# A change to a kernel

A Trainium2 kernel in raw Bass. Each change is traced through the code before it is run; then its result is given, and at the end why.

## The inputs

The reference program's inputs, by name, type and shape:

~~~text
x: float32 [4, 256, 256]
ctx_512: float32 [4, 256, 64]
g_xattn: float32 [1]
g_ffn: float32 [1]
L0_xattn_W: float32 [1, 128]
L0_xattn_b: float32 [1]
L0_ffn_w_router: float32 [256, 32]
L0_ffn_corr_bias: float32 [32]
L0_ffn_gate_w: float32 [32, 256, 176]
L0_ffn_up_w: float32 [32, 256, 176]
L0_ffn_down_w: float32 [32, 176, 256]
L0_ffn_sh_gate_w: float32 [256, 352]
L0_ffn_sh_up_w: float32 [256, 352]
L0_ffn_sh_down_w: float32 [352, 256]
~~~

## The kernel

This version passes the check below. Parts that the changes do not touch are left out, as marked.

~~~python
from contextlib import ExitStack
import concourse.bass as bass
from concourse import mybir
F32 = mybir.dt.float32
BF16 = mybir.dt.bfloat16
I32 = mybir.dt.int32
ALU = mybir.AluOpType
ACT = mybir.ActivationFunctionType
X = mybir.AxisListType.X
P = 128
P_ASEM = 0.6
EPS = 1e-5
TOPK = 6
GROUPS = 8
TOPK_GROUPS = 4
ROUND = 16
XRING = 4
YRING = ROUND
SUMS = 3
ABSENT = -3.0e38
CHOSEN = 3.0e38
BARRED = -1.0e30
def gated_xattn_moe(nc, x, ctx, g_xattn, g_ffn, w_adj, b_adj, w_router, corr_bias, gate_w, up_w, down_w,
                    sh_gate_w, sh_up_w, sh_down_w, out):
    B, N, H = x.shape
    D = ctx.shape[2]
    E, _, M = gate_w.shape
    T = B * N
    J = T // P
    HALVES = N // P
    K = H // P
    I = 2
    MI = M // I
    MS = sh_gate_w.shape[1]
    CHUNKS = [slice(c, min(c + P, MS)) for c in range(0, MS, P)]
    C = len(CHUNKS)
    PER = E // GROUPS
    PAIRS = T * TOPK
    TILES = (PAIRS - E) // P + E
    ROUNDS = -(-TILES // ROUND)
    LEAST = -(-PAIRS // (P * ROUND)) - 1
    ROW = H + E + 1
    REGION = P + T
    GROUP = J // B
    JH = J // 2
    BATCH = E // 8
    EARLY = ROUND + ROUND // 2
    SEGS = 3
    LAG = 2
    GUARDS = 4
    INTO = [s % SUMS for s in range(ROUND - 1)] + [1]
    LEFT = sorted(range(SUMS), key=lambda i: max(s for s in range(ROUND) if INTO[s] == i))
    PLACED = [range(0, GROUP), range(GROUP, JH), range(JH, J)]
    with ExitStack() as stack:
        def sb(name, shape, dt=F32):
            return stack.enter_context(nc.sbuf_tensor(name, shape, dt))
        def bank(name):
            return stack.enter_context(nc.psum_tensor(name, [P, 512], F32))
        def sem(name):
            return stack.enter_context(nc.semaphore(name))
        rows_dram = nc.dram_tensor("rows_dram", [E * REGION + P, ROW], F32, kind="Internal").ap()
        zero_dram = nc.dram_tensor("zero_dram", [P, ROW], F32, kind="Internal").ap()
        sums_dram = [nc.dram_tensor(f"sum{i}_dram", [T + P, H], F32, kind="Internal").ap() for i in range(SUMS)]
        wgu = sb("wgu", [P, E, 2, K, M])
        wd = sb("wd", [MI, E, I, H])
        sgate = sb("sgate", [P, K, MS])
        sup = sb("sup", [P, K, MS])
        sdown = sb("sdown", [P, C, H])
        xs = sb("xs", [P, J, H])
        rows = sb("rows", [P, J, ROW])
        xn = rows[:, :, 0:H]
        comb = rows[:, :, H:H + E]
        xnT = sb("xnT", [P, K, T])
        ctxT = xnT[0:D, 0, :]
        xg = sb("xg", [P, XRING, ROW])
        ident = sb("ident", [P, P])
        before = sb("before", [P, P], BF16)
        ones = sb("ones", [P, P], BF16)
        region = sb("region", [P, E])
        expert = sb("expert", [P, E])
        iota_i = sb("iota_i", [P, E], I32)
        part_f = sb("part_f", [P, 1])
        back_f = sb("back_f", [P, 1])
        zeros = sb("zeros", [P, ROW])
        dump_f = sb("dump_f", [P, 1])
        half_f = sb("half_f", [P, 1])
# ... lines 87 to 123 left out
        need = sb("need", [P, 2])
        limit = sb("limit", [P, 1])
        begin = sb("begin", [P, 1])
        tile_of = sb("tile_of", [P, 2])
        tiles = sb("tiles", [2, P], I32)
        low = sb("low", [P, P])
        high = sb("high", [P, P])
        round_at = sb("round_at", [1, ROUNDS - 2])
        round_is = sb("round_is", [1, ROUNDS - 2])
        last_f = sb("last_f", [1, 1])
        last_i = sb("last_i", [1, 1], I32)
        idx = sb("idx", [P, YRING], I32)
        wt = sb("wt", [P, YRING])
        sgate_flat = sgate[:, :, :].rearrange("p k m -> p (k m)")
        sg = sgate_flat[:, 0:2 * M].rearrange("p (a m) -> p a m", a=2)
        h = sgate_flat[:, 2 * M:4 * M].rearrange("p (a m) -> p a m", a=2)
        hT = sup[:, :, :].rearrange("p k m -> p (k m)")[:, 0:4 * P].rearrange("p (a k t) -> p a k t", a=2, k=2)
        xT = sdown[:, :, :].rearrange("p i c -> p (i c)")[:, 0:4 * P].rearrange("p (s k t) -> p s k t", s=2, k=K)
        y = ([xnT[:, k, s * H:(s + 1) * H] for k in range(K) for s in range(T // H)]
             + [w[:, :, :].rearrange("p j e -> p (j e)")[:, 0:H] for w in (scores, chosen, key, mark)]
             + [rows[:, j, 0:H] for j in range(4)])
        ON_ROWS = YRING - 4
        late = wgu[:, E - BATCH:E, :, :, :].rearrange("p e g k m -> p (e g k m)")
        sh = late[:, 0:2 * C * GROUP * P].rearrange("p (a c t) -> p a c t", a=2, c=C)
        work = late[:, 2 * C * GROUP * P:2 * C * GROUP * P + 4 * H].rearrange("p (a c) -> p a c", a=4)
        ctx_sb = work[:, 0:2, :].rearrange("p a (b d) -> p (a b) d", d=D)
        sig = work
        sfc = comb
        pair = chosen[:, :, :].rearrange("p j e -> p (j e)").rearrange("p (a b) -> p a b", a=4)
        sums = [wgu[:, i * 4:i * 4 + 3, :, :, :].rearrange("p e g k m -> p (e g k m)")[:, 0:J * H].rearrange("p (j c) -> p j c", c=H)
                for i in range(SUMS)]
        pX = [bank(f"pX{i}") for i in range(2)]
        pG = [bank(f"pG{i}") for i in range(2)]
        pH = [bank(f"pH{i}") for i in range(2)]
        pY = [bank(f"pY{i}") for i in range(2)]
        sj_banks = [pG[0], pG[1], pY[0], pY[1]]
        si_bank, warm_bank = pH[0], pH[1]
        pos_banks = [pY[0], pH[0], pH[1]]
        count_bank = pH[1][:, 4 * E:6 * E]
        tiles_bank, limit_bank = pH[0][0:2, 0:P], pH[0][:, P:2 * P]
        s_xin = [sem(f"s_xin{b}") for b in range(B)]
        s_ctx, s_wadj, s_gates, s_cb, s_wr, s_shw = (sem(n) for n in
            ("s_ctx", "s_wadj", "s_gates", "s_cb", "s_wr", "s_shw"))
        s_expw = [sem(f"s_expw{i}") for i in range(8)]
        s_ready = sem("s_ready")
        s_const, s_clear, s_zero = sem("s_const"), sem("s_clear"), sem("s_zero")
        s_guard = [sem(f"s_guard{i}") for i in range(GUARDS)]
        s_dve, s_pool, s_table = sem("s_dve"), sem("s_pool"), sem("s_table")
        s_tanh, s_ctxT, s_ctxTc, s_wide, s_sj, s_sib = (sem(n) for n in
            ("s_tanh", "s_ctxT", "s_ctxTc", "s_wide", "s_sj", "s_sib"))
        s_var, s_rstd, s_sig, s_x1 = sem("s_var"), sem("s_rstd"), sem("s_sig"), sem("s_x1")
        s_xn, s_xnT, s_xnTc, s_logit, s_score = (sem(n) for n in ("s_xn", "s_xnT", "s_xnTc", "s_logit", "s_score"))
        s_chosen, s_pos, s_slot, s_tile_of, s_tableT, s_tiles = (sem(n) for n in
            ("s_chosen", "s_pos", "s_slot", "s_tile_of", "s_tableT", "s_tiles"))
        s_scat, s_rest, s_phase = sem("s_scat"), sem("s_rest"), sem("s_phase")
        s_shg, s_shs, s_shh, s_shy, s_shyc = (sem(n) for n in ("s_shg", "s_shs", "s_shh", "s_shy", "s_shyc"))
        s_gu, s_silu, s_h, s_hT, s_hTc, s_y, s_yc = (sem(n) for n in
            ("s_gu", "s_silu", "s_h", "s_hT", "s_hTc", "s_y", "s_yc"))
        s_xT, s_xTc, s_taken = sem("s_xT"), sem("s_xTc"), sem("s_taken")
        s_go, s_passed = sem("s_go"), sem("s_passed")
        s_load = [sem(f"s_load{i}") for i in range(XRING)]
        s_add = [sem(f"s_add{i}") for i in range(YRING)]
        s_sums = [[sem(f"s_sum{i}_{b}") for b in range(B)] for i in range(SUMS)]
        s_fin, s_out = sem("s_fin"), sem("s_out")
        x_rows = x.rearrange("b (h p) c -> p (b h) c", p=P)
        out_rows = out.rearrange("b (h p) c -> p (b h) c", p=P)
        block = stack.enter_context(nc.Block())
        def load_last(eng):
            return eng.value_load(last_i[0:1, 0:1], min_val=LEAST - 1, max_val=ROUNDS - 2) + 1
        def load(eng, t, s, free=True, all_placed=False):
            v = eng.value_load(tiles[1:2, bass.ds(t, 1)], min_val=0, max_val=4 * (E * REGION - P) + 3)
            at = v >> 2
            if not all_placed:
                eng.wait_ge(s_phase, (v & 3) + 1)
                eng.sem_inc(s_passed, 1)
            if free:
                eng.wait_ge(s_xT, t - (XRING - 1))
                eng.sem_inc(s_passed, 1)
                eng.wait_ge(s_taken, t - (XRING - 1))
                eng.sem_inc(s_passed, 1)
            eng.dma_start(xg[:, s % XRING, :], rows_dram[bass.ds(at, P), :]).then_inc(s_load[s % XRING], 16)
        @block.sync
        def _(sp):
            def weights_there(i):
                sp.wait_ge(s_expw[i], 48)
                sp.sem_inc(s_ready, BATCH)
            sp.dma_start(ctx_sb, ctx.rearrange("b (h p) d -> p (b h) d", p=P)).then_inc(s_ctx, 16)
            for b in range(B):
                sp.dma_start(xs[:, b * HALVES:(b + 1) * HALVES, :],
                             x_rows[:, b * HALVES:(b + 1) * HALVES, :]).then_inc(s_xin[b], 16)
            sp.dma_start(gates[:, 0:1], g_xattn.partition_broadcast(P)).then_inc(s_gates, 16)
            sp.dma_start(gates[:, 1:2], g_ffn.partition_broadcast(P)).then_inc(s_gates, 16)
            sp.dma_start(badj[:, :], b_adj.partition_broadcast(P)).then_inc(s_gates, 16)
            sp.dma_start(cb[:, :], corr_bias.partition_broadcast(P)).then_inc(s_cb, 16)
            sp.dma_start(wr[:, :, :], w_router.rearrange("(p k) e -> p k e", k=K)).then_inc(s_wr, 16)
            sp.dma_start(sgate[:, :, :], sh_gate_w.rearrange("(p k) m -> p k m", k=K)).then_inc(s_shw, 16)
            sp.dma_start(sup[:, :, :], sh_up_w.rearrange("(p k) m -> p k m", k=K)).then_inc(s_shw, 16)
            for i, c in enumerate(CHUNKS):
                sp.dma_start(sdown[0:c.stop - c.start, i, :], sh_down_w[c, :]).then_inc(s_shw, 16)
            sp.sem_inc(s_phase, 1)
            for i in range(8):
                es = slice(i * BATCH, (i + 1) * BATCH)
                sp.dma_start(wd[:, es, :, :].rearrange("p e i c -> p e (i c)"),
                             down_w[es].rearrange("e (p i) c -> p e (i c)", i=I)).then_inc(s_expw[i], 16)
                if i == 7:
                    sp.wait_ge(s_x1, J)
                    sp.wait_ge(s_shy, J)
                for g, w in enumerate((gate_w, up_w)):
                    sp.dma_start(wgu[:, es, g, :, :].rearrange("p e k m -> p e (k m)"),
                                 w[es].rearrange("e (p k) m -> p e (k m)", k=K)).then_inc(s_expw[i], 16)
                if i >= LAG:
                    weights_there(i - LAG)
            for i in range(8 - LAG, 8):
                weights_there(i)
            sp.wait_ge(s_rest, 16 * (J - JH) * TOPK)
            sp.sem_inc(s_phase, 1)
            sp.wait_ge(s_zero, 16)
            guards = rows_dram[0:E * REGION, :].rearrange("(e q) c -> e (q c)", q=REGION)[:, 0:P * ROW]
            for i in range(GUARDS):
                es = slice(i * E // GUARDS, (i + 1) * E // GUARDS)
                if i >= 2:
                    sp.wait_ge(s_guard[i - 2], 16)
                sp.dma_start(guards[es].rearrange("e (a n) -> e a n", a=16),
                             zero_dram.rearrange("q c -> (q c)").rearrange("(a n) -> a n", a=16).unsqueeze(0)
                             .to_broadcast([E // GUARDS, 16, P * ROW // 16])).then_inc(s_guard[i], 16)
            for i in range(GUARDS - 2, GUARDS):
                sp.wait_ge(s_guard[i], 16)
            sp.sem_inc(s_phase, 1)
            sp.wait_ge(s_tiles, 1)
            last = load_last(sp)
            for t in range(EARLY, 2 * ROUND):
                load(sp, t, t % ROUND, all_placed=True)
            with sp.Fori(2, ROUNDS) as i:
                with sp.If(i < last + 1):
                    for s in range(ROUND):
                        load(sp, i * ROUND + s, s, all_placed=True)
            sp.wait_ge(s_gu, last * ROUND + ROUND)
            sp.sem_inc(s_passed, 1)
            for i in LEFT:
                for s in [s for s in range(ROUND) if INTO[s] == i]:
                    sp.wait_ge(s_add[s], (last + 1) * 16)
                    sp.sem_inc(s_passed, 1)
                for b in range(B):
                    js = slice(b * HALVES, (b + 1) * HALVES)
# ... lines 268 to 275 left out
        def _(pool):
            made = [0]
            def chain(ins):
                made[0] += 1
                ins.then_inc(s_pool, 1)
                pool.wait_ge(s_pool, made[0])
            def number(to, pattern, base, channel):
                n = pattern[0][1]
                chain(pool.iota(iota_i[0:to.shape[0], 0:n], pattern=pattern, base=base, channel_multiplier=channel))
                chain(pool.tensor_copy(to, iota_i[0:to.shape[0], 0:n]))
            chain(pool.memset(ident[:, :], 0.0))
            pool.affine_select(out=ident[:, :], in_=ident[:, :], compare_op=ALU.not_equal, fill=1.0,
                               base=0, pattern=[[-1, P]], channel_multiplier=1).then_inc(s_const, 1)
            pool.memset(power[:, :], -0.5)
            pool.memset(ones[:, :], 1.0)
            chain(pool.memset(before[:, :], 0.0))
            pool.affine_select(out=before[:, :], in_=before[:, :], compare_op=ALU.is_ge, fill=1.0,
                               base=0, pattern=[[-1, P]], channel_multiplier=1).then_inc(s_const, 1)
            number(part_f[:, :], [[0, 1]], 0, 1)
            number(back_f[:, :], [[0, 1]], P - 1, -1)
            number(dump_f[:, :], [[0, 1]], T, 1)
            number(region[:, :], [[REGION, E]], P + 1, 0)
            number(expert[:, :], [[1, E]], 0, 0)
            number(round_at[:, :], [[ROUND, ROUNDS - 2]], 2 * ROUND, 0)
            chain(pool.memset(zeros[:, :], 0.0))
            pool.iota(rows[:, :, H + E:ROW].bitcast(I32).rearrange("p j o -> p (j o)"), pattern=[[P, J]], base=0,
                      channel_multiplier=1).then_inc(s_const, 1)
            pool.wait_ge(s_var, 1)
            pool.tensor_tensor(out=rstd[:, :], in0=rstd[:, :], in1=power[:, :], op=ALU.pow).then_inc(s_rstd, 1)
            def second_rstd(b):
                g = slice(b * GROUP, (b + 1) * GROUP)
                pool.wait_ge(s_var, b + 2)
                pool.tensor_tensor(out=rstd2[:, g], in0=rstd2[:, g], in1=power[:, g], op=ALU.pow).then_inc(s_rstd, 1)
            for b in range(2):
                second_rstd(b)
            for i in range(SUMS):
                pool.dma_start(sums_dram[i].rearrange("(j p) c -> p j c", p=P),
                               zeros[:, 0:H].unsqueeze(1).to_broadcast([P, J + 1, H])).then_inc(s_clear, 16)
            pool.dma_start(zero_dram, zeros[:, :]).then_inc(s_zero, 16)
            def place(j, k):
                done = s_scat if j < JH else s_rest
                pool.indirect_dma_start(rows_dram[:, :], bass.IndirectOffsetOnAxis(ap=row_i[:, j, k:k + 1], axis=0),
                                        rows[:, j, :], None).then_inc(done, 16)
            def add(t, s, i):
                if isinstance(t, int) and t < SUMS:
                    pool.wait_ge(s_clear, 16 * SUMS)
                else:
                    prior = [n for n in range(-ROUND, s) if INTO[n % ROUND] == INTO[s]][-1]
                    pool.wait_ge(s_add[prior % ROUND], 16 * i + (16 if prior >= 0 else 0))
                pool.wait_ge(s_yc, t + 1)
                pool.sem_inc(s_go, 1)
                pool.indirect_dma_start(sums_dram[INTO[s]][:, :], bass.IndirectOffsetOnAxis(ap=idx[:, s:s + 1], axis=0),
                                        y[s], None, compute_op=ALU.add).then_inc(s_add[s], 16)
            for j in range(JH):
                pool.wait_ge(s_slot, 1 + [j in js for js in PLACED].index(True))
                for k in range(TOPK):
                    place(j, k)
                    if j == 0 and k in (0, 2):
                        second_rstd(2 + k // 2)
            pool.wait_ge(s_slot, 3)
            for j in range(JH, J):
                for k in range(TOPK):
                    place(j, k)
            for t in range(ROUND):
                add(t, t, 0)
            last = load_last(pool)
            with pool.Fori(1, ROUNDS) as i:
                with pool.If(i < last + 1):
                    for s in range(ROUND):
                        add(i * ROUND + s, s, i)
        @block.scalar
        def _(act):
            for c in range(2):
                act.dma_start(wij[:, c:c + 1], w_adj[:, c * D:(c + 1) * D].rearrange("o d -> d o")).then_inc(s_wadj, 16)
            act.wait_ge(s_wadj, 32)
            nc.scalar.activation(tg[0:D, :], wij[:, :], ACT.Silu).then_inc(s_table, 1)
            act.wait_ge(s_table, 1)
            for c in range(2):
                act.wait_ge(s_ctxT, c + 1)
                nc.scalar.activation(ctxT[:, c * 512:(c + 1) * 512], pX[c][0:D, :], ACT.Copy).then_inc(s_ctxTc, 1)
            act.wait_ge(s_gates, 48)
            nc.scalar.activation(tg[:, :], gates[:, :], ACT.Tanh).then_inc(s_tanh, 1)
            act.wait_ge(s_sib, 1)
            def sigmoid(j):
                nc.scalar.activation(xs[:, j, :], xs[:, j, :], ACT.Identity, scale=xa[:, j:j + 1],
                                     bias=xc[:, j:j + 1]).then_inc(s_sig, 1)
                if j % HALVES == 0:
                    act.wait_ge(s_sj, j // HALVES + 2)
                if j >= 4:
                    act.wait_ge(s_x1, j - 3)
                nc.scalar.activation(sig[:, j % 4, :], sj_banks[j // HALVES][:, 0:N], ACT.Tanh,
                                     bias=sib[:, j:j + 1], scale=0.5).then_inc(s_sig, 1)
            def copy_xnT(b):
                for j in range(b * GROUP, (b + 1) * GROUP):
                    act.wait_ge(s_xnT, j + 1)
                    nc.scalar.activation(xnT[:, :, j * P:(j + 1) * P],
                                         pX[j % 2][:, 0:K * P].rearrange("p (k t) -> p k t", k=K),
                                         ACT.Copy).then_inc(s_xnTc, 1)
            def score(b):
                act.wait_ge(s_logit, b + 1)
                nc.scalar.activation(scores[:, b * GROUP:(b + 1) * GROUP, :].rearrange("p j e -> p (j e)"),
                                     pH[b % 2][:, 0:GROUP * E], ACT.Tanh, scale=0.5).then_inc(s_score, 1)
            def shared_silu(u):
                b, c = u // C, u % C
                m = CHUNKS[c].stop - CHUNKS[c].start
                act.wait_ge(s_shg, u + 1)
                if b >= 2:
                    act.wait_ge(s_shy, (b - 1) * GROUP)
                nc.scalar.activation(sh[0:m, b % 2, c, :], pG[u % 2][0:m, 0:GROUP * P], ACT.Silu).then_inc(s_shs, 1)
            for j in range(4):
# ... lines 386 to 402 left out
            for u in range(5, 12):
                shared_silu(u)
            def copy_xT(t, par):
                act.wait_ge(s_xT, t + 1)
                nc.scalar.activation(xT[:, par, :, :].rearrange("p k t -> p (k t)"), pX[par][:, 0:K * P],
                                     ACT.Copy).then_inc(s_xTc, 1)
            def silu(t, par):
                act.wait_ge(s_gu, t + 1)
                nc.scalar.activation(sg[:, par, :], pG[par][:, 0:M], ACT.Silu).then_inc(s_silu, 1)
            def scale_y(t, s, reused, i):
                act.wait_ge(s_y, t + 1)
                act.wait_ge(s_taken, t + 1)
                if reused:
                    act.wait_ge(s_add[s], i * 16)
                if s >= ON_ROWS and not reused:
                    act.wait_ge(s_rest, 16 * (J - JH) * TOPK)
                nc.scalar.activation(y[s], pY[s % 2][:, 0:H], ACT.Copy, scale=wt[:, s:s + 1]).then_inc(s_yc, 1)
            act.wait_ge(s_tiles, 1)
            act.wait_ge(s_scat, 16 * JH * TOPK)
            for t in range(XRING):
                load(act, t, t, free=False)
            copy_xT(0, 0)
            copy_xT(1, 1)
            silu(0, 0)
            def turn(i, s, left=ROUND, old=2, fetch=False):
                t = i * ROUND + s
                if left > 2:
                    copy_xT(t + 2, s % 2)
                if left > 1:
                    silu(t + 1, (s + 1) % 2)
                if fetch:
                    load(act, t + XRING, (s + XRING) % ROUND)
                if s:
                    scale_y(t - 1, s - 1, old > 0, i)
                elif old:
                    scale_y(t - 1, ROUND - 1, old > 1, i - 1)
# ... lines 439 to 450 left out
        def _(pe):
            def keep_busy(n):
                for _ in range(n):
                    nc.tensor.matmul(warm_bank[:, 0:P], ident[:, :], ident[:, :], start=True, stop=True)
            pe.wait_ge(s_const, 1)
            keep_busy(6)
            pe.wait_ge(s_ctx, 16)
# ... lines 458 to 467 left out
            for b in range(B):
                nc.tensor.matmul(sj_banks[b][:, 0:N], wj_wide[:, :],
                                 ctxT[:, b * N:(b + 1) * N], start=True, stop=True).then_inc(s_sj, 1)
            keep_busy(10)
            def router(b):
# ... lines 473 to 508 left out
            def shared_gate_up(u):
                b, c = u // C, CHUNKS[u % C]
                m = c.stop - c.start
                if u < 2:
                    pe.wait_ge(s_sig, 4 * (u + 1))
                else:
                    pe.wait_ge(s_shh, u - 1)
                for i, w in enumerate((sgate, sup)):
                    for k in range(K):
                        ins = nc.tensor.matmul(pG[u % 2][0:m, i * GROUP * P:(i + 1) * GROUP * P], w[:, k, c],
                                               xnT[:, k, b * GROUP * P:(b + 1) * GROUP * P], start=(k == 0), stop=(k == K - 1))
                ins.then_inc(s_shg, 1)
            def shared_down(b):
                pe.wait_ge(s_shh, C * (b + 1))
                for j in range(b * GROUP, (b + 1) * GROUP):
                    if j >= 2:
                        pe.wait_ge(s_shyc, j - 1)
                    for i, c in enumerate(CHUNKS):
                        m = c.stop - c.start
                        ins = nc.tensor.matmul(pY[j % 2][:, 0:H], sh[0:m, b % 2, i, (j % GROUP) * P:(j % GROUP + 1) * P],
                                               sdown[0:m, i, :], start=(i == 0), stop=(i == C - 1))
                    ins.then_inc(s_shy, 1)
# ... lines 531 to 535 left out
            shared_gate_up(1)
            pe.wait_ge(s_const, 2)
            pe.wait_ge(s_sig, 2 * J)
            places(0)
# ... lines 540 to 560 left out
            pe.wait_ge(s_tile_of, 1)
            nc.tensor.transpose(tiles_bank, tile_of[:, :], ident[:, :])
            nc.tensor.matmul(limit_bank, limit[:, 0:1].to_broadcast([P, P]), ident[:, :],
                             start=True, stop=True).then_inc(s_tableT, 1)
            shared_down(3)
            pe.wait_ge(s_tiles, 1)
            def transpose_x(s, rounds, par):
                pe.wait_ge(s_load[s], 16 * rounds)
                for k in range(K):
                    ins = nc.tensor.transpose(pX[par][:, k * P:(k + 1) * P], xg[:, s, 0:H].rearrange("t (p k) -> t k p", k=K)[:, k, :], ident[:, :])
                ins.then_inc(s_xT, 1)
            def gate_up(t, par, e):
                pe.wait_ge(s_xTc, t + 1)
                for k in range(K):
                    ins = nc.tensor.matmul(pG[par][:, 0:2 * M].rearrange("t (g m) -> t g m", g=2), xT[:, par, k, :],
                                           wgu[:, bass.ds(e, 1), :, k, :].rearrange("p e g m -> p (e g) m"),
                                           start=(k == 0), stop=(k == K - 1))
                ins.then_inc(s_gu, 1)
            def turn_h(t, par):
                pe.wait_ge(s_h, t + 1)
                for i in range(I):
                    ins = nc.tensor.transpose(pH[par][0:MI, i * P:(i + 1) * P],
                                              h[:, par, :].rearrange("t (p i) -> t i p", i=I)[:, i, :], ident[:, :])
                ins.then_inc(s_hT, 1)
            def down(t, par, e):
                for i in range(I):
                    ins = nc.tensor.matmul(pY[par][:, 0:H], hT[0:MI, par, i, :], wd[:, bass.ds(e, 1), i, :],
                                           start=(i == 0), stop=(i == I - 1))
                ins.then_inc(s_y, 1)
            def look_up(t):
                return pe.value_load(tiles[0:1, bass.ds(t, 1)], min_val=0, max_val=E - 1)
# ... lines 592 to 596 left out
            gate_up(0, 0, e_first)
            def iteration(i, first=False, tiles=None):
                e = e_next = None
                for s in range(ROUND):
# ... lines 601 to 631 left out
        def _(dve):
            made = [0]
            V = nc.vector
            def link(ins):
                made[0] += 1
                ins.then_inc(s_dve, 1)
                dve.wait_ge(s_dve, made[0])
# ... lines 639 to 642 left out
            dve.wait_ge(s_wadj, 32)
            V.tensor_copy(wj_wide[:, :], wij[:, 1:2].to_broadcast([D, P])).then_inc(s_wide, 1)
            for j in range(J):
                if j % HALVES == 0:
# ... lines 647 to 651 left out
            link(ins)
            V.tensor_scalar(rstd[:, :], mv[:, :, 1], EPS, None, ALU.add).then_inc(s_var, 1)
            dve.wait_ge(s_tanh, 1)
            V.tensor_scalar(kx[:, 0:1], tg[:, 0:1], 1.0 - P_ASEM, None, ALU.mult)
# ... lines 656 to 662 left out
            dve.wait_ge(s_sj, 1)
            V.tensor_scalar(sib[:, :], si_bank[:, 0:J], badj[:, 0:1], 0.5, ALU.add, ALU.mult).then_inc(s_sib, 1)
            def norm_group(b):
                dve.wait_ge(s_rstd, b + 2)
                for j in range(b * GROUP, (b + 1) * GROUP):
                    V.tensor_scalar(xn[:, j, :], xs[:, j, :], mv[:, j, 0:1], rstd2[:, j:j + 1],
                                    ALU.subtract, ALU.mult).then_inc(s_xn, 1)
            def mix_group(b):
                for j in range(b * GROUP, (b + 1) * GROUP):
                    dve.wait_ge(s_sig, 2 * j + 2)
                    V.scalar_tensor_tensor(xs[:, j, :], sig[:, j % 4, :], kx[:, 1:2], xs[:, j, :],
                                           op0=ALU.mult, op1=ALU.add).then_inc(s_x1, 1)
            def measure_group(b):
                js = range(b * GROUP, (b + 1) * GROUP)
                dve.wait_ge(s_x1, js.stop)
                for j in js:
                    ins = V.bn_stats(stats[:, j, :], xs[:, j, :])
                link(ins)
                for j in js:
                    ins = V.bn_aggr(mv[:, j, :], stats[:, j, :])
                link(ins)
                V.tensor_scalar(rstd2[:, js.start:js.stop], mv[:, js.start:js.stop, 1], EPS, None, ALU.add).then_inc(s_var, 1)
            mix_group(0)
            measure_group(0)
# ... lines 687 to 691 left out
            link(V.tensor_scalar(cb[:, :], cb[:, :], 0.5, None, ALU.add))
            dve.wait_ge(s_const, 3)
            def choose(js, marks, keys, n, top):
                for j in js:
                    ins = V.max(best[:, j, :], keys[:, j, 0:n])
                link(ins)
                link(V.memset(best[:, js.start:js.stop, top:8], ABSENT))
                for j in js:
                    ins = V.match_replace(out=marks[:, j, :], in_to_replace=best[:, j, :], in_values=keys[:, j, :],
                                          imm_value=CHOSEN)
                link(ins)
# ... lines 703 to 723 left out
            def bar_groups(b):
                js = PLACED[b]
                g = slice(js.start, js.stop)
                link(V.tensor_scalar(gmark[:, g, 0:GROUPS], gmark[:, g, 0:GROUPS], CHOSEN, BARRED, ALU.is_lt, ALU.mult))
                for j in js:
                    ins = V.tensor_tensor(key[:, j, 0:E].rearrange("p (g e) -> p g e", e=PER),
                                          sfc[:, j, :].rearrange("p (g e) -> p g e", e=PER),
                                          gmark[:, j, 0:GROUPS].unsqueeze(2).to_broadcast([P, GROUPS, PER]), ALU.add)
                link(ins)
            def choose_experts(b):
                js = PLACED[b]
                g = slice(js.start, js.stop)
                choose(js, mark, key, E, TOPK)
                V.tensor_scalar(chosen_b[:, g, :], mark[:, g, 0:E], CHOSEN, None, ALU.is_equal).then_inc(s_chosen, 1)
                link(V.tensor_scalar(chosen[:, g, :], mark[:, g, 0:E], CHOSEN, None, ALU.is_equal))
                V.scalar_tensor_tensor(comb[:, g, :], scores[:, g, :], tg[:, 1:2], chosen[:, g, :],
                                       op0=ALU.mult, op1=ALU.mult)
            def choose_rows(b):
                js = PLACED[b]
                many = len(js)
                g = slice(js.start, js.stop)
                dve.wait_ge(s_pos, b + 1)
                link(V.tensor_tensor(mark[:, g, 0:E], pos_banks[b][:, 0:many * E].rearrange("p (j e) -> p j e", e=E),
                                     region[:, :].unsqueeze(1).to_broadcast([P, many, E]), ALU.add))
                link(V.tensor_tensor(mark[:, g, 0:E], mark[:, g, 0:E], chosen[:, g, :], ALU.mult))
                for j in js:
                    ins = V.max(best[:, j, :], mark[:, j, 0:E])
                link(ins)
                V.tensor_scalar(row_i[:, g, :], best[:, g, :], -1.0, None, ALU.add).then_inc(s_slot, 1)
            def shared_gate(u):
                b, c = u // C, u % C
                m = CHUNKS[c].stop - CHUNKS[c].start
                dve.wait_ge(s_shs, u + 1)
                V.tensor_tensor(sh[0:m, b % 2, c, :], sh[0:m, b % 2, c, :], pG[u % 2][0:m, GROUP * P:2 * GROUP * P],
                                ALU.mult).then_inc(s_shh, 1)
            def shared_add(b):
                for j in range(b * GROUP, (b + 1) * GROUP):
                    dve.wait_ge(s_shy, j + 1)
                    V.scalar_tensor_tensor(xs[:, j, :], pY[j % 2][:, 0:H], tg[:, 1:2], xs[:, j, :],
                                           op0=ALU.mult, op1=ALU.add).then_inc(s_shyc, 1)
            choose_groups(0)
            bar_groups(0)
# ... lines 766 to 795 left out
            V.tensor_copy(cnt_i[:, 0:2, :].rearrange("p a e -> p (a e)"), count_bank)
            link(V.tensor_scalar(cnt_i[:, 2, :], count_bank[:, E:2 * E], float(P - 1), None, ALU.add))
            link(V.tensor_scalar(upto_i[:, :, :], cnt_i[:, :, :], P.bit_length() - 1, None, ALU.logical_shift_right))
            link(V.tensor_copy(upto[:, 1:1 + SEGS, :], upto_i[:, :, :]))
            link(V.tensor_tensor(seg[:, :, :], upto[:, 1:1 + SEGS, :], upto[:, 0:SEGS, :], ALU.subtract))
            link(V.tensor_tensor_scan(tend[:, :, :].rearrange("p a e -> p (a e)"), seg[:, :, :].rearrange("p a e -> p (a e)"),
                                      zero[:, 0:1].to_broadcast([P, SEGS * E]), 0.0, ALU.add, ALU.add))
            V.tensor_tensor(tbase[:, :, :], tend[:, :, :], seg[:, :, :], ALU.subtract)
            V.tensor_scalar(need[:, :], tend[:, 0:2, E - 1], part_f[:, 0:1], None, ALU.is_le)
            V.tensor_scalar(past[:, :, :], tend[:, :, :], part_f[:, 0:1], None, ALU.is_le)
            link(V.tensor_scalar(round_is[:, :], round_at[:, :], tend[0:1, SEGS - 1, E - 1:E], None, ALU.is_lt))
            V.tensor_tensor(need[:, 0:1], need[:, 0:1], need[:, 1:2], ALU.add)
            link(V.tensor_scalar(cur[:, :, :], tbase[:, :, :], part_f[:, 0:1], None, ALU.is_le))
            V.tensor_tensor(cur[:, :, :], cur[:, :, :], past[:, :, :], ALU.subtract)
            V.reduce_sum(last_f[:, :], round_is[:, :], axis=X)
            link(V.tensor_tensor(tbase[:, :, :], upto[:, 0:SEGS, :], tbase[:, :, :], ALU.subtract))
            wide = cur[:, :, :].rearrange("p a e -> p (a e)")
            V.tensor_tensor(picked[:, 0, :].rearrange("p (a e) -> p a e", a=SEGS), cur[:, :, :],
                            expert[:, :].unsqueeze(1).to_broadcast([P, SEGS, E]), ALU.mult)
            V.scalar_tensor_tensor(picked[:, 1, :], tbase[:, :, :].rearrange("p a e -> p (a e)"), part_f[:, 0:1], wide,
                                   op0=ALU.add, op1=ALU.mult)
            V.tensor_tensor(picked[:, 2, :].rearrange("p (a e) -> p a e", a=SEGS), cur[:, :, :],
                            counted[:, 1, :].unsqueeze(1).to_broadcast([P, SEGS, E]), ALU.mult)
            link(V.tensor_copy(last_i[:, :], last_f[:, :]))
            link(V.reduce_sum(found[:, :], picked[:, :, :], axis=X))
            link(V.scalar_tensor_tensor(limit[:, :], found[:, 1:2], -float(P), found[:, 2:3], op0=ALU.mult, op1=ALU.add))
            V.tensor_copy(tile_of[:, 0:1], found[:, 0:1])
            V.scalar_tensor_tensor(tile_of[:, 1:2], found[:, 0:1], float(REGION // P), found[:, 1:2],
                                   op0=ALU.mult, op1=ALU.add)
            link(V.tensor_scalar(begin[:, :], limit[:, :], float(P), None, ALU.min))
            link(V.scalar_tensor_tensor(tile_of[:, 1:2], tile_of[:, 1:2], float(P), begin[:, :], op0=ALU.mult, op1=ALU.add))
            V.scalar_tensor_tensor(tile_of[:, 1:2], tile_of[:, 1:2], 4.0, need[:, 0:1],
                                   op0=ALU.mult, op1=ALU.add).then_inc(s_tile_of, 1)
            shared_gate(10)
            shared_add(2)
            shared_gate(11)
            dve.wait_ge(s_tableT, 1)
            V.tensor_copy(tiles[:, :], tiles_bank).then_inc(s_tiles, 1)
            V.tensor_scalar(high[:, :], limit_bank, back_f[:, 0:1], float(T + P - 1), ALU.is_gt, ALU.mult)
            link(V.tensor_scalar(low[:, :], limit_bank, back_f[:, 0:1], dump_f[:, 0:1], ALU.is_le, ALU.mult))
            link(V.tensor_tensor(high[:, :], high[:, :], low[:, :], ALU.max))
            dve.wait_ge(s_tiles, 1)
            shared_add(3)
            def gate(t, par):
                dve.wait_ge(s_silu, t + 1)
                V.tensor_tensor(h[:, par, :], sg[:, par, :], pG[par][:, M:2 * M], ALU.mult).then_inc(s_h, 1)
            def copy_hT(t, par):
                dve.wait_ge(s_hT, t + 1)
                V.tensor_copy(hT[0:MI, par, :, :].rearrange("p i t -> p (i t)"), pH[par][0:MI, 0:I * P]).then_inc(s_hTc, 1)
            def take(t, s, i, used=True):
                e = dve.value_load(tiles[0:1, bass.ds(t, 1)], min_val=0, max_val=E - 1)
                dve.wait_ge(s_load[s % XRING], 16 * (ROUND // XRING) * i + (16 * (s // XRING) + 16))
                V.tensor_copy(wt[:, s:s + 1], xg[:, s % XRING, bass.ds(e + H, 1)])
                if used:
                    dve.wait_ge(s_add[s], 16 * i)
                V.tensor_scalar(idx[:, s:s + 1], xg[:, s % XRING, H + E:ROW].bitcast(I32), high[:, bass.ds(t, 1)],
                                low[:, bass.ds(t, 1)], ALU.min, ALU.max).then_inc(s_taken, 1)
            take(0, 0, 0, used=False)
            gate(0, 0)
            def turn(i, s, left=ROUND, first=False):
                t = i * ROUND + s
                copy_hT(t, s % 2)
                if left > 1:
                    gate(t + 1, (s + 1) % 2)
                    take(t + 1, (s + 1) % ROUND, i + (s + 1) // ROUND, used=not first or s + 1 >= ROUND)
            for s in range(ROUND):
                turn(0, s, first=True)
            last = load_last(dve)
            with dve.Fori(1, ROUNDS - 1) as i:
# ... lines 865 to 883 left out
_INS = ['x', 'ctx_512', 'g_xattn', 'g_ffn', 'L0_xattn_W', 'L0_xattn_b', 'L0_ffn_w_router', 'L0_ffn_corr_bias',
        'L0_ffn_gate_w', 'L0_ffn_up_w', 'L0_ffn_down_w', 'L0_ffn_sh_gate_w', 'L0_ffn_sh_up_w', 'L0_ffn_sh_down_w']
_OUTS = [((4, 256, 256), 'float32')]
def kernel(**inputs):
# ... lines 888 to 893 left out
    for name in _INS:
        a = _np.ascontiguousarray(inputs[name])
        arrays[f"in_{name}_dram"] = a
        args.append(nc.dram_tensor(f"in_{name}_dram", a.shape, _mybir.dt.from_np(a.dtype), kind="ExternalInput").ap())
    for i, (shape, dtype) in enumerate(_OUTS):
        dt = _mybir.dt.from_np(_np.dtype(dtype))
        args.append(nc.dram_tensor(f"out_{i}_dram", shape, dt, kind="ExternalOutput").ap())
# ... lines 901 to 905 left out
~~~

## The check

Each version is built for the chip and then run in the instruction-level simulator with its race detector on. The run must end, and the outputs must be finite and agree with the reference within bounds. A version can fail by a data race, a semaphore race, a deadlock, NaN or inf, wrong values, a read of memory that it has not written, or a refusal by the build. The simulator fills memory that was never written with NaN and refuses most reads of bytes that still belong to an earlier tile. The race detector takes semaphore waits and drains, with what follows from them, as order. Queue order serves between TensorE's matmuls and transposes, except in the row-tile case below; on another engine it does not order a compute instruction's write after an earlier compute instruction's read, whatever the distance. It also counts as data races, when nothing orders them, two engines on one PSUM bank and 32-partition quadrant, reads included; two matmuls from different row tiles of one tiling mode into one bank and quadrant; and two Pool instructions in which different Q7 cores both read or both write the same 16 partitions, the cores being counted from each operand's start partition. A wait on an engine's compute instruction covers its earlier compute instructions. Most reads of SBUF or PSUM bytes last written under another tensor's name are refused, padding included.

## Change 1, to the kernel above

~~~diff
--- before.py
+++ after.py
@@ -14,7 +14,7 @@
 GROUPS = 8
 TOPK_GROUPS = 4
 ROUND = 16
-XRING = 4
+XRING = 8
 YRING = ROUND
 SUMS = 3
 ABSENT = -3.0e38
@@ -39,15 +39,18 @@
     TILES = (PAIRS - E) // P + E
     ROUNDS = -(-TILES // ROUND)
     LEAST = -(-PAIRS // (P * ROUND)) - 1
+    FULL = -(-(PAIRS - E * (P - 1)) // P)
     ROW = H + E + 1
     REGION = P + T
     GROUP = J // B
     JH = J // 2
+    REST = 16 * (J - JH) * TOPK
     BATCH = E // 8
     EARLY = ROUND + ROUND // 2
     SEGS = 3
     LAG = 2
-    GUARDS = 4
+    GUARDS = 16
+    AHEAD = 4
     INTO = [s % SUMS for s in range(ROUND - 1)] + [1]
     LEFT = sorted(range(SUMS), key=lambda i: max(s for s in range(ROUND) if INTO[s] == i))
     PLACED = [range(0, GROUP), range(GROUP, JH), range(JH, J)]
@@ -59,7 +62,6 @@
         def sem(name):
             return stack.enter_context(nc.semaphore(name))
         rows_dram = nc.dram_tensor("rows_dram", [E * REGION + P, ROW], F32, kind="Internal").ap()
-        zero_dram = nc.dram_tensor("zero_dram", [P, ROW], F32, kind="Internal").ap()
         sums_dram = [nc.dram_tensor(f"sum{i}_dram", [T + P, H], F32, kind="Internal").ap() for i in range(SUMS)]
         wgu = sb("wgu", [P, E, 2, K, M])
         wd = sb("wd", [MI, E, I, H])
@@ -72,7 +74,8 @@
         comb = rows[:, :, H:H + E]
         xnT = sb("xnT", [P, K, T])
         ctxT = xnT[0:D, 0, :]
-        xg = sb("xg", [P, XRING, ROW])
+        xg_own = sb("xg", [P, XRING - JH, ROW])
+        xg = [xg_own[:, i, :] for i in range(XRING - JH)] + [rows[:, j, :] for j in range(JH)]
         ident = sb("ident", [P, P])
         before = sb("before", [P, P], BF16)
         ones = sb("ones", [P, P], BF16)
@@ -141,8 +144,8 @@
         xT = sdown[:, :, :].rearrange("p i c -> p (i c)")[:, 0:4 * P].rearrange("p (s k t) -> p s k t", s=2, k=K)
         y = ([xnT[:, k, s * H:(s + 1) * H] for k in range(K) for s in range(T // H)]
              + [w[:, :, :].rearrange("p j e -> p (j e)")[:, 0:H] for w in (scores, chosen, key, mark)]
-             + [rows[:, j, 0:H] for j in range(4)])
-        ON_ROWS = YRING - 4
+             + [rows[:, j, 0:H] for j in range(JH, J)])
+        ON_ROWS = YRING - (J - JH)
         late = wgu[:, E - BATCH:E, :, :, :].rearrange("p e g k m -> p (e g k m)")
         sh = late[:, 0:2 * C * GROUP * P].rearrange("p (a c t) -> p a c t", a=2, c=C)
         work = late[:, 2 * C * GROUP * P:2 * C * GROUP * P + 4 * H].rearrange("p (a c) -> p a c", a=4)
@@ -166,7 +169,7 @@
             ("s_ctx", "s_wadj", "s_gates", "s_cb", "s_wr", "s_shw"))
         s_expw = [sem(f"s_expw{i}") for i in range(8)]
         s_ready = sem("s_ready")
-        s_const, s_clear, s_zero = sem("s_const"), sem("s_clear"), sem("s_zero")
+        s_const, s_clear = sem("s_const"), sem("s_clear")
         s_guard = [sem(f"s_guard{i}") for i in range(GUARDS)]
         s_dve, s_pool, s_table = sem("s_dve"), sem("s_pool"), sem("s_table")
         s_tanh, s_ctxT, s_ctxTc, s_wide, s_sj, s_sib = (sem(n) for n in
@@ -175,7 +178,7 @@
         s_xn, s_xnT, s_xnTc, s_logit, s_score = (sem(n) for n in ("s_xn", "s_xnT", "s_xnTc", "s_logit", "s_score"))
         s_chosen, s_pos, s_slot, s_tile_of, s_tableT, s_tiles = (sem(n) for n in
             ("s_chosen", "s_pos", "s_slot", "s_tile_of", "s_tableT", "s_tiles"))
-        s_scat, s_rest, s_phase = sem("s_scat"), sem("s_rest"), sem("s_phase")
+        s_scat, s_rest, s_guarded = sem("s_scat"), sem("s_rest"), sem("s_guarded")
         s_shg, s_shs, s_shh, s_shy, s_shyc = (sem(n) for n in ("s_shg", "s_shs", "s_shh", "s_shy", "s_shyc"))
         s_gu, s_silu, s_h, s_hT, s_hTc, s_y, s_yc = (sem(n) for n in
             ("s_gu", "s_silu", "s_h", "s_hT", "s_hTc", "s_y", "s_yc"))
@@ -190,18 +193,21 @@
         block = stack.enter_context(nc.Block())
         def load_last(eng):
             return eng.value_load(last_i[0:1, 0:1], min_val=LEAST - 1, max_val=ROUNDS - 2) + 1
-        def load(eng, t, s, free=True, all_placed=False):
+        def load(eng, t, s, all_placed=False):
             v = eng.value_load(tiles[1:2, bass.ds(t, 1)], min_val=0, max_val=4 * (E * REGION - P) + 3)
             at = v >> 2
             if not all_placed:
-                eng.wait_ge(s_phase, (v & 3) + 1)
+                eng.wait_ge(s_rest, (v & 1) * (REST - 1) + 1)
                 eng.sem_inc(s_passed, 1)
-            if free:
+                if t >= FULL:
+                    eng.wait_ge(s_guarded, ((v >> 1) & 1) + 1)
+                    eng.sem_inc(s_passed, 1)
+            if not isinstance(t, int) or t >= XRING:
                 eng.wait_ge(s_xT, t - (XRING - 1))
                 eng.sem_inc(s_passed, 1)
                 eng.wait_ge(s_taken, t - (XRING - 1))
                 eng.sem_inc(s_passed, 1)
-            eng.dma_start(xg[:, s % XRING, :], rows_dram[bass.ds(at, P), :]).then_inc(s_load[s % XRING], 16)
+            eng.dma_start(xg[s % XRING], rows_dram[bass.ds(at, P), :]).then_inc(s_load[s % XRING], 16)
         @block.sync
         def _(sp):
             def weights_there(i):
@@ -220,8 +226,8 @@
             sp.dma_start(sup[:, :, :], sh_up_w.rearrange("(p k) m -> p k m", k=K)).then_inc(s_shw, 16)
             for i, c in enumerate(CHUNKS):
                 sp.dma_start(sdown[0:c.stop - c.start, i, :], sh_down_w[c, :]).then_inc(s_shw, 16)
-            sp.sem_inc(s_phase, 1)
-            for i in range(8):
+            sp.sem_inc(s_guarded, 1)
+            def weights(i):
                 es = slice(i * BATCH, (i + 1) * BATCH)
                 sp.dma_start(wd[:, es, :, :].rearrange("p e i c -> p e (i c)"),
                              down_w[es].rearrange("e (p i) c -> p e (i c)", i=I)).then_inc(s_expw[i], 16)
@@ -231,25 +237,30 @@
                 for g, w in enumerate((gate_w, up_w)):
                     sp.dma_start(wgu[:, es, g, :, :].rearrange("p e k m -> p e (k m)"),
                                  w[es].rearrange("e (p k) m -> p e (k m)", k=K)).then_inc(s_expw[i], 16)
+            for i in range(AHEAD):
+                weights(i)
                 if i >= LAG:
                     weights_there(i - LAG)
+            sp.wait_ge(s_tiles, 1)
+            sp.wait_ge(s_scat, 16 * JH * TOPK)
+            for t in range(XRING):
+                load(sp, t, t)
+            for i in range(AHEAD, 8):
+                weights(i)
+                weights_there(i - LAG)
             for i in range(8 - LAG, 8):
                 weights_there(i)
-            sp.wait_ge(s_rest, 16 * (J - JH) * TOPK)
-            sp.sem_inc(s_phase, 1)
-            sp.wait_ge(s_zero, 16)
-            guards = rows_dram[0:E * REGION, :].rearrange("(e q) c -> e (q c)", q=REGION)[:, 0:P * ROW]
+            sp.wait_ge(s_const, 3)
             for i in range(GUARDS):
                 es = slice(i * E // GUARDS, (i + 1) * E // GUARDS)
                 if i >= 2:
                     sp.wait_ge(s_guard[i - 2], 16)
-                sp.dma_start(guards[es].rearrange("e (a n) -> e a n", a=16),
-                             zero_dram.rearrange("q c -> (q c)").rearrange("(a n) -> a n", a=16).unsqueeze(0)
-                             .to_broadcast([E // GUARDS, 16, P * ROW // 16])).then_inc(s_guard[i], 16)
+                sp.dma_start(rows_dram[0:E * REGION, :].rearrange("(e q) c -> q e c", q=REGION)[0:P, es, :],
+                             zeros[:, :].unsqueeze(1).to_broadcast([P, E // GUARDS, ROW])).then_inc(s_guard[i], 16)
             for i in range(GUARDS - 2, GUARDS):
                 sp.wait_ge(s_guard[i], 16)
-            sp.sem_inc(s_phase, 1)
-            sp.wait_ge(s_tiles, 1)
+            sp.sem_inc(s_guarded, 1)
+            sp.wait_ge(s_rest, REST)
             last = load_last(sp)
             for t in range(EARLY, 2 * ROUND):
                 load(sp, t, t % ROUND, all_placed=True)
@@ -311,7 +322,6 @@
             for i in range(SUMS):
                 pool.dma_start(sums_dram[i].rearrange("(j p) c -> p j c", p=P),
                                zeros[:, 0:H].unsqueeze(1).to_broadcast([P, J + 1, H])).then_inc(s_clear, 16)
-            pool.dma_start(zero_dram, zeros[:, :]).then_inc(s_zero, 16)
             def place(j, k):
                 done = s_scat if j < JH else s_rest
                 pool.indirect_dma_start(rows_dram[:, :], bass.IndirectOffsetOnAxis(ap=row_i[:, j, k:k + 1], axis=0),
@@ -415,12 +425,9 @@
                 if reused:
                     act.wait_ge(s_add[s], i * 16)
                 if s >= ON_ROWS and not reused:
-                    act.wait_ge(s_rest, 16 * (J - JH) * TOPK)
+                    act.wait_ge(s_rest, REST)
                 nc.scalar.activation(y[s], pY[s % 2][:, 0:H], ACT.Copy, scale=wt[:, s:s + 1]).then_inc(s_yc, 1)
             act.wait_ge(s_tiles, 1)
-            act.wait_ge(s_scat, 16 * JH * TOPK)
-            for t in range(XRING):
-                load(act, t, t, free=False)
             copy_xT(0, 0)
             copy_xT(1, 1)
             silu(0, 0)
@@ -567,7 +574,7 @@
             def transpose_x(s, rounds, par):
                 pe.wait_ge(s_load[s], 16 * rounds)
                 for k in range(K):
-                    ins = nc.tensor.transpose(pX[par][:, k * P:(k + 1) * P], xg[:, s, 0:H].rearrange("t (p k) -> t k p", k=K)[:, k, :], ident[:, :])
+                    ins = nc.tensor.transpose(pX[par][:, k * P:(k + 1) * P], xg[s][:, 0:H].rearrange("t (p k) -> t k p", k=K)[:, k, :], ident[:, :])
                 ins.then_inc(s_xT, 1)
             def gate_up(t, par, e):
                 pe.wait_ge(s_xTc, t + 1)
@@ -804,7 +811,7 @@
             V.tensor_scalar(need[:, :], tend[:, 0:2, E - 1], part_f[:, 0:1], None, ALU.is_le)
             V.tensor_scalar(past[:, :, :], tend[:, :, :], part_f[:, 0:1], None, ALU.is_le)
             link(V.tensor_scalar(round_is[:, :], round_at[:, :], tend[0:1, SEGS - 1, E - 1:E], None, ALU.is_lt))
-            V.tensor_tensor(need[:, 0:1], need[:, 0:1], need[:, 1:2], ALU.add)
+            V.scalar_tensor_tensor(need[:, 0:1], need[:, 1:2], 2.0, need[:, 0:1], op0=ALU.mult, op1=ALU.add)
             link(V.tensor_scalar(cur[:, :, :], tbase[:, :, :], part_f[:, 0:1], None, ALU.is_le))
             V.tensor_tensor(cur[:, :, :], cur[:, :, :], past[:, :, :], ALU.subtract)
             V.reduce_sum(last_f[:, :], round_is[:, :], axis=X)
@@ -845,10 +852,10 @@
             def take(t, s, i, used=True):
                 e = dve.value_load(tiles[0:1, bass.ds(t, 1)], min_val=0, max_val=E - 1)
                 dve.wait_ge(s_load[s % XRING], 16 * (ROUND // XRING) * i + (16 * (s // XRING) + 16))
-                V.tensor_copy(wt[:, s:s + 1], xg[:, s % XRING, bass.ds(e + H, 1)])
+                V.tensor_copy(wt[:, s:s + 1], xg[s % XRING][:, bass.ds(e + H, 1)])
                 if used:
                     dve.wait_ge(s_add[s], 16 * i)
-                V.tensor_scalar(idx[:, s:s + 1], xg[:, s % XRING, H + E:ROW].bitcast(I32), high[:, bass.ds(t, 1)],
+                V.tensor_scalar(idx[:, s:s + 1], xg[s % XRING][:, H + E:ROW].bitcast(I32), high[:, bass.ds(t, 1)],
                                 low[:, bass.ds(t, 1)], ALU.min, ALU.max).then_inc(s_taken, 1)
             take(0, 0, 0, used=False)
             gate(0, 0)
~~~

### Trace

1. The hunks, in order.
- `XRING` 4 to 8. New `FULL`, `REST`, `AHEAD`. `GUARDS` 4 to 16.
- `zero_dram` and `s_zero` go.
- `xg` becomes a list: four slots in tensor `xg`, four in `rows[:, 0..3]`. `y[12..15]` moves to `rows[:, 4..7]`.
- `s_phase` is replaced by `s_guarded` and by direct waits on `s_rest`.
- `load` has new wait values; SP, not ACT, now loads tiles 0 to 7, between weight batches 3 and 4.
- The guard writes read `zeros` from SBUF. SP waits for `REST` before the late loads.
- ACT loses its `s_scat` wait and first loads. `need` is encoded as bits.
- PE and DVE index the new list.

2. Sizes. `shared_silu` runs to u = 11, so B*C = 12, C = 3. The aliases `2 * M:4 * M` on `sgate`, the `sums` slices and `late` fit M = 176, MS = 352, E = 32. With B = 4, N = 256, H = 256: T = 1024, J = 8, GROUP = 2, JH = 4, ROW = 289, REGION = 1152, PAIRS = 6144, TILES = 79, ROUNDS = 5. FULL = ceil(2080/128) = 17. REST = 16*4*6 = 384.

3. Space and semaphores. The `xg` tensor keeps 4 slots, so SBUF does not grow. `s_guard` adds 12, `s_load` 4, `s_zero` goes: net 15. The printed list goes from about 104 to about 119, below the 256 that the Trainium skill's overview gives. Closed.

4. Are rows 0..3 free when SP loads slots 4..7? Their last readers are `place(j, k)` for j < 4, all on `s_scat`. SP has `sp.wait_ge(s_scat, 16 * JH * TOPK)`, the full 384. DVE's writes and reads of `comb`, and PE's transposes of `xn`, precede `s_tiles` (DVE waits `s_tableT` first). The later reads use the name `rows`, under which the DMA writes. Closed.

5. Is `y[12..15]` on rows 4..7 free? Those rows are read by `place` for j = 4..7 on `s_rest`; `scale_y` waits `s_rest >= REST` when `s >= ON_ROWS and not reused`, with ON_ROWS = 12. They do not meet the ring slots, which hold rows 0..3. Closed.

6. Does ACT still have order after `s_scat`, having lost the wait? Its first load is t = 8, which waits `s_xT >= 1`. That comes from PE after `s_load[0]`, which comes from an SP DMA issued after the `s_scat` wait. The order follows through. Slot reuse: t = 8 waits `s_xT >= 1` and `s_taken >= 1`, so both readers of tile 0 are finished; t = 23 waits 16 of each. SP's t = 24 waits 17 of each. `s_load[0]` gets its increments from t = 0, 8, 16, 24 and so on, each after DVE has waited for the previous one. Closed.

7. `take` for s = 8, i = 0 waits 16*2*0 + 16*1 + 16 = 32 on `s_load[0]`; for i = 1, s = 0 it waits 48. Both agree with two loads per slot per round. PE's matching counts are in `iteration`, partly left out, as are ACT's fetch calls for t = 8..23.

8. The new encoding. `need0` is 1 past the tiles filled by the first half; `need1` is 1 past all full tiles, and implies `need0`. The low bits are 0, 1 or 3. The operands are [P,1] SBUF slices after a `link`. The greatest value stays near 147,456, exact below 2^24. `v & 1` asks for all the rows, `(v >> 1) & 1` for the guards.

9. Is it safe to omit the guard wait for `t < FULL`? Full tiles number at least ceil((6144 - 32*127)/128) = 17, and they are numbered first, so t = 0..16 are never partial. Full tiles start at e*1152 + 128 or later, outside guard rows 0..127. Closed.

10. Guards. `sp.wait_ge(s_const, 3)` follows the third inc, on the `iota` after `chain(pool.memset(zeros[:, :], 0.0))`, so `zeros` is written. Source and destination are both [128, 2, 289]. Sixteen DMAs cover experts in pairs; each `s_guard[i]` is waited for before the second `sp.sem_inc(s_guarded, 1)`. `s_guarded` has only two increments, both in SP's order. Closed.

11. Does SP block itself? SP waits `s_tiles` after batch 3. `s_tiles` needs DVE, PE and the shared weights, all issued earlier; no expert weight is needed. `s_rest` needs `s_slot` 3 and Pool's issues only. Batch 7 waits `s_shy` = J, from `shared_down(3)`, which comes before PE's `s_tiles` wait. `s_ready` increments: batches 0, 1, then 2..5, then 6, 7. No cycle.

12. Now the new row wait: `eng.wait_ge(s_rest, (v & 1) * (REST - 1) + 1)`. For v & 1 = 1 the value is 384, the full total, which every increment must help to meet. For v & 1 = 0 the value is 1. What meets 1? The first increment must come from one of the 24 `place` DMAs of j = 4..7, each `.then_inc(done, 16)` with `done = s_rest`. Pool issues them with no wait between: `for j in range(JH, J): for k in range(TOPK): place(j, k)`.

13. Are those 24 completions ordered? The Trainium skill's DMA page says that two DMAs through the same engine are not ordered, that a shared semaphore's intermediate value does not say which bytes landed, and that in-flight DMAs should not share one for such a wait. So `s_rest >= 1` can be met by place(4,0), place(4,1) or any of the others.

14. Does anything earlier make the increments complete, or ordered, before the wait? SP has waited `s_tiles` and `s_scat`. `s_tiles` comes from DVE and PE, neither of which waits on `s_rest`. `s_scat` is raised by other DMAs. So the increments stay unordered with the wait. The old `s_phase >= 1` was met by a single `sp.sem_inc`.

15. Does that hurt the data? A tile with v & 1 = 0 reads only first-half rows, which `s_scat` covers, so the values are right. The defect is solely that different increments can meet the wait, which the check counts as a semaphore race.

16. Is the value 1 reached? That needs an expert with at least 128 of the 3072 first-half pairs, with an average of 96. Grouped routing with a bias makes one likely, and tile 0 is then of that kind. It rests on the data; if no expert reaches 128, every wait is 384.

17. Other partial waits on DMA semaphores: `s_expw[i]` 48 of 48, `s_scat` 384 of 384, `s_clear` 48 of 48, `s_guard[i]` 16 each, `s_load` with one outstanding per slot. The new `s_rest >= 1` is the only printed wait below a total that unordered DMAs share.

18. Forecast. The ring, the row aliases, the guards and the SP order close. The one open point is the wait of 1 on `s_rest` while 24 unordered DMAs raise it, met at SP's first loads if tile 0 is a first-half tile. A semaphore race is expected; a pass remains possible if the data never gives such a tile or the detector orders one queue's increments.

Verdict before the run: it fails with a semaphore race (chance of passing: 39 in 100).

### Result

The version failed with a semaphore race.

~~~text
SemaphoreRace: SP (I-102) waits for semaphore $162 s_rest >= 1, which can be met by Pool (I-1167) (incremented it to 16) and also by Pool (I-1221) (incremented it to 304): on hardware the wait may pass after either.
~~~

## Trying a fix

Steps 12 to 14 found this fault: SP's `s_rest >= 1` is the `v & 1` = 0 case, and Pool's unordered `place` completions raised it to 16 and to 304. A repair needs ordered increments; Pool can signal before placing and after `REST`, without blocking SP.

~~~diff
--- before.py
+++ after.py
@@ -180,4 +180,5 @@
             ("s_chosen", "s_pos", "s_slot", "s_tile_of", "s_tableT", "s_tiles"))
         s_scat, s_rest, s_guarded = sem("s_scat"), sem("s_rest"), sem("s_guarded")
+        s_placed = sem("s_placed")
         s_shg, s_shs, s_shh, s_shy, s_shyc = (sem(n) for n in ("s_shg", "s_shs", "s_shh", "s_shy", "s_shyc"))
         s_gu, s_silu, s_h, s_hT, s_hTc, s_y, s_yc = (sem(n) for n in
@@ -198,5 +199,5 @@
             at = v >> 2
             if not all_placed:
-                eng.wait_ge(s_rest, (v & 1) * (REST - 1) + 1)
+                eng.wait_ge(s_placed, (v & 1) + 1)
                 eng.sem_inc(s_passed, 1)
                 if t >= FULL:
@@ -343,8 +344,11 @@
                     if j == 0 and k in (0, 2):
                         second_rstd(2 + k // 2)
+            pool.sem_inc(s_placed, 1)
             pool.wait_ge(s_slot, 3)
             for j in range(JH, J):
                 for k in range(TOPK):
                     place(j, k)
+            pool.wait_ge(s_rest, REST)
+            pool.sem_inc(s_placed, 1)
             for t in range(ROUND):
                 add(t, t, 0)
~~~

Pool makes both increments of `s_placed` in its own order, so the second follows the one that a wait for 1 counts. A wait for 2 still covers all 384 counts of `s_rest`. Pool's added wait depends only on DMAs already issued, so no cycle appears. One semaphore is added. The remaining risk is a fault hidden behind the first, in the left-out fetch calls or in guards now written during placement. Chance of passing: 77 in 100.

The patched version passed the check.

The run confirms that the race is gone and that no second fault shows in the check; the patched version was not run on a chip. The patch cures the fault, since each increment of `s_placed` has a fixed place in Pool's order. It gives up an overlap: Pool's first `add` now also waits for the whole second-half scatter. The ring, the SP loads and the bit encoding stay. Ordered increments were not strictly needed, as the text before the patch has it: a wait for `REST` on every tile would also have a single meaning, but it would hold the first-half tiles until the second-half scatter is complete.

## Why change 1 failed

An increment that a wait did not count is safe if it is ordered after the wait or after the increments that were counted; this rule is settled from the check's own tools. The `place` completions have neither order, as step 13's reading of the Trainium skill's DMA page shows. Before the change, `s_phase >= 1` was met by one `sp.sem_inc`, and the next came later in SP's order.

A chip would likely not be harmed: the early tile's rows are already covered, as step 15 says.

The trace in hindsight. Steps 12 to 14 decided it, and they hold. The recount agrees: 24 × 16 = 384, 104 semaphores before and 119 after change 1, 120 in the patched version, FULL = 17. The result settles the doubt in step 16: a wait with value 1 is reached. It also settles step 18's doubt whether the increments of one queue's DMAs count as ordered: they do not. Step 16 rested on a guess about routing data, and step 7 left PE's load counts and ACT's fetches to unprinted lines. The failing run stopped at this race, so the other closures are supported by the patched version, which keeps that code and passed.

To carry over. When a wait is on a semaphore that several in-flight DMAs raise, check every value the wait expression can take. While those DMAs are not yet waited for, a value below the total passes the check only if each increment that the wait does not count is ordered after the wait or after the increments that it counts; that the data is already covered elsewhere does not change this.
